# A change to a kernel

A Trainium2 kernel in Tile. Each change is traced through the code before it is run; then its result is given, and at the end why.

## The inputs

The reference program's inputs, by name, type and shape:

~~~text
x: float32 [4096, 512]
adj: int32 [4096, 4096]
L0_gnn_W: float32 [8, 512, 64]
L0_gnn_a: float32 [8, 128, 1]
L1_gnn_W1: float32 [8, 512, 64]
L1_gnn_a1: float32 [8, 128]
L1_gnn_Wo: float32 [512, 512]
L1_gnn_ao: float32 [1024]
L1_gnn_lin1_w: float32 [512, 1024]
L1_gnn_lin1_b: float32 [1024]
L1_gnn_lin2_w: float32 [1024, 512]
L1_gnn_lin2_b: float32 [512]
~~~

## The kernel

This version passes the check below. Parts that the changes do not touch are left out, as marked.

~~~python
import heapq
import math
from contextlib import ExitStack
import concourse.bass as bass
import concourse.tile as tile
from concourse import mybir
from concourse.bass import ts
from concourse.masks import make_identity
from concourse._compat import with_exitstack
F32 = mybir.dt.float32
BF16 = mybir.dt.bfloat16
I32 = mybir.dt.int32
# ... lines 13 to 17 left out
PSUM = bass.MemoryType.PSUM
DRAM = bass.MemoryType.DRAM
P = 128
N = 4096
F = 512
NT = N // P
NB = 512
NBLK = N // NB
NJ = NB // P
FC = F // P
# ... lines 28 to 35 left out
HS = 8
DM = 64
HN = P // 2
GC = 6
GB = 5
KW = 512
FAR = -1e30
WIDE = 21
HD = DM + 1
DB = 2
DW = 4
# ... lines 47 to 50 left out
RATE = 0.00195312 / (sum((i + 1) ** -0.5 for i in range(N)) / N) ** 2
# ... lines 52 to 62 left out
class Part:
    def __init__(self, t):
# ... lines 65 to 70 left out
        while j < self.top:
            lim = min(self.top, (j // 1024 + 1) * 1024)
            lam, k = 0.0, j
            while k < lim:
# ... lines 75 to 82 left out
        lam = sum(rate(top, j) for j in range(N))
        k = 8
        while tail(lam, k) > 2e-6:
            k += 8
        self.k = k
        lams = [
            sum(rate(n, j) for n in range(top + h * HN, top + (h + 1) * HN) for j in range(N))
# ... lines 90 to 92 left out
        self.n = room(sum(lams))
# ... lines 94 to 96 left out
        assert self.off > 0 and self.chunks[0] + self.chunks[1] >= self.n
    def units(self):
# ... lines 99 to 101 left out
        for _ in range(steps - 1):
            assert a + size <= self.off and b - size >= self.chunks[0]
            out.append(([(a, size), (b - size, size)], list(range(size)), list(range(size, 2 * size))))
            a, b = a + size, b - size
        assert b - a <= GC
# ... lines 107 to 137 left out
):
# ... lines 139 to 142 left out
    const = ctx.enter_context(tc.tile_pool(name="const", bufs=1))
    dram = ctx.enter_context(tc.tile_pool(name="dram", bufs=1, space=DRAM))
    ident = const.tile([P, P], F32, name="ident")
    make_identity(nc, ident)
    ones = const.tile([P, P], F32, name="ones")
    nc.gpsimd.memset(ones, 1.0)
# ... lines 149 to 162 left out
    def row_of(rows, h, lo, n):
        flat = rows.rearrange("a b -> (a b)")
        return flat[h * N + lo : h * N + lo + n].partition_broadcast(P)
    def load_projection(pool, st, w, a):
# ... lines 167 to 171 left out
        with tc.tile_pool(name=f"wload_{st.name}", bufs=2) as wp:
# ... lines 173 to 181 left out
    def project(sb, ps, st, proj, src, t):
        w_sb, wa = proj
        hs, dm = st.heads, st.dim
        xt = sb.tile([P, FC, P], F32, name="xt")
        pt = ps.tile([P, FC, P], F32, name="pt")
        for c in range(FC):
            nc.tensor.transpose(pt[:, c, :], src[:, ts(c, P)], ident)
        nc.scalar.copy(xt, pt)
        ph = ps.tile([P, hs, dm], F32, name="ph")
        for c in range(FC):
            nc.tensor.matmul(ph, xt[:, c, :], w_sb[:, c], start=(c == 0), stop=(c == FC - 1))
        pa = ps.tile([P, 2, hs], F32, name="pa")
        for c in range(FC):
            nc.tensor.matmul(pa, xt[:, c, :], wa[:, c], start=(c == 0), stop=(c == FC - 1))
# ... lines 196 to 198 left out
        nc.scalar.copy(h_sb[:, :, :dm], ph)
# ... lines 200 to 202 left out
    def to_rows(sb, ps, cols, rows, hs):
        flat = cols.rearrange("p h t -> p (h t)")
        total = hs * NT
        for lo in range(0, total, P):
            n = min(P, total - lo)
            pr = ps.tile([P, P], F32, name="pr")
            nc.tensor.transpose(pr[:n, :], flat[:, lo : lo + n], ident)
            rsb = sb.tile([P, P], F32, name="rsb")
            nc.vector.tensor_copy(rsb[:n, :], pr[:n, :])
            nc.sync.dma_start(rows[lo : lo + n, :], rsb[:n, :])
    def row_shifts(st, first):
        hs = st.heads
        with tc.tile_pool(name=f"mx_{st.name}", bufs=1) as big, tc.tile_pool(
            name=f"mx2_{st.name}", bufs=2
        ) as sb, tc.tile_pool(name=f"mxp_{st.name}", bufs=2, space=PSUM) as ps:
# ... lines 218 to 265 left out
    def column_sums(pool, ps, st, hsb):
# ... lines 267 to 269 left out
        for lo in range(0, w, step):
            pc = ps.tile([P, step], F32, name="pc")
            for c in range(NT):
                nc.tensor.matmul(
                    pc, ones, hsb[:, c, lo : lo + step], start=(c == 0), stop=(c == NT - 1)
# ... lines 275 to 278 left out
        tiles = []
# ... lines 280 to 306 left out
            lg = sb.tile([P, G, NB], F32, name="lg")
# ... lines 308 to 324 left out
        mv = sb.tile([P, NJ, 2], F32, name="mv")
# ... lines 326 to 336 left out
    def heads_attention(st, first, nxt, proj_of, finish):
        hs, dm, w = st.heads, st.dim, st.width
        with ExitStack() as pools:
            big = pools.enter_context(tc.tile_pool(name=f"big_{st.name}", bufs=1))
            proj = load_projection(big, nxt, *proj_of)
# ... lines 342 to 344 left out
            ps = pools.enter_context(tc.tile_pool(name=f"ps_{st.name}", bufs=1, space=PSUM))
            hsb = load_h(big, st)
            cs = column_sums(big, ps, st, hsb).rearrange("p (h w) -> p h w", h=hs)
            for b in range(NBLK):
                masks = load_mask(sb, sb, b, first)
                num = big.tile([P, NJ, hs, w], F32, name="num")
                for h in range(hs):
# ... lines 352 to 364 left out
                    for j in range(NJ):
                        nc.tensor.transpose(po[:, j, :w], ot[:, ts(j, P)], ident[:w, :w])
                    nc.scalar.copy(num[:, :, h, :], po[:, :, :w])
                o = big.tile([P, NJ, F], F32, name="o")
                for j in range(NJ):
# ... lines 370 to 373 left out
                    nc.gpsimd.tensor_mul(fix, cs, none[:, :, None].to_broadcast([P, hs, w]))
# ... lines 375 to 377 left out
                    nc.gpsimd.tensor_mul(
                        o[:, j, :].rearrange("p (h o) -> p h o", h=hs),
                        nj[:, :, :dm],
                        rd[:, :, None].to_broadcast([P, hs, dm]),
                    )
                finish(sb, o, b)
                for j in range(NJ):
                    project(sb, ps, nxt, proj, o[:, j, :], b * NJ + j)
# ... lines 386 to 390 left out
        tiles = [o[:, j, :] for j in range(NJ)]
# ... lines 392 to 397 left out
    with tc.tile_pool(name="pre1", bufs=1) as big, tc.tile_pool(name="pre", bufs=3) as sb, \
            tc.tile_pool(name="prep", bufs=2, space=PSUM) as ps:
        proj = load_projection(big, st0, w0, a0)
        for t in range(NT):
            xr = sb.tile([P, F], F32, name="xr")
            nc.sync.dma_start(xr, x[ts(t, P), :])
            project(sb, ps, st0, proj, xr, t)
# ... lines 405 to 410 left out
    with tc.tile_pool(name="big_l2", bufs=1) as big, tc.tile_pool(name="sb_l2", bufs=2) as sb, \
            tc.tile_pool(name="wk_l2", bufs=2) as wk, \
            tc.tile_pool(name="acc_l2", bufs=1, space=PSUM) as pacc, \
            tc.tile_pool(name="ps_l2", bufs=1, space=PSUM) as ps:
# ... lines 415 to 423 left out
        nc.tensor.transpose(pb, l1b_r, ident[:HC, :HC])
# ... lines 425 to 428 left out
        for c in range(FC):
            for k in range(NT):
                nc.tensor.matmul(
                    pcs[:, c : c + 1], hsb[:, k, ts(c, P)], ones[:, :1],
# ... lines 433 to 436 left out
        for b in range(NBLK):
# ... lines 438 to 452 left out
            for i in range(G):
                nc.tensor.matmul(den, ones, total[:, i, :], start=(i == 0), stop=(i == G - 1))
# ... lines 455 to 509 left out
):
    nc = tc.nc
    pts = parts()
    for n, p in enumerate(pts):
        p.first = sum(q.n for q in pts[:n])
        p.at = sum(q.blocks for q in pts[:n])
    total = sum(p.n for p in pts)
    blocks_ = sum(p.blocks for p in pts)
# ... lines 518 to 520 left out
    const = ctx.enter_context(tc.tile_pool(name="sconst", bufs=1))
    layers = ctx.enter_context(ExitStack())
    lists_ = layers.enter_context(tc.tile_pool(name="slists", bufs=1, side="right"))
    dram = ctx.enter_context(tc.tile_pool(name="sdram", bufs=1, space=DRAM))
    nc.scalar.preload_act_table_set("natural_log_exp_and_others")
    ident = const.tile([P, P], F32, name="s_ident")
    make_identity(nc, ident)
    ident_b = const.tile([P, P], BF16, name="s_identb")
    nc.vector.tensor_copy(ident_b, ident)
    half_b = const.tile([P, P], BF16, name="s_halfb")
    nc.vector.tensor_scalar(half_b, ident, 0.5, None, op0=OP.mult)
    ones_w = const.tile([P, P], F32, name="s_ones")
    nc.gpsimd.memset(ones_w, 1.0)
    ones = ones_w[:, 0:1]
# ... lines 535 to 552 left out
    class Stage2:
        def __init__(self, name, heads, dim, dest_first):
            self.name, self.heads, self.dim, self.dest_first = name, heads, dim, dest_first
            self.row = F + heads if heads > 1 else F + 2
            self.part = HF + heads // 2
            self.wide = HF + heads
            self.table = dram.tile([N + 1, self.row], F32, name=f"table_{name}")
# ... lines 560 to 563 left out
            self.xparts = lists_.tile([P, FC, NT], F32, name=f"xparts_{name}")
# ... lines 565 to 568 left out
    def by_head(a):
        n = a.shape[-1] // HD * HD
        if len(a.shape) == 2:
# ... lines 572 to 612 left out
    def turn_in(sb, ps, st, src, t):
        pt = ps.tile([P, FC, P], F32, name="pt", tag="ph")
        for c in range(FC):
            nc.tensor.transpose(pt[:, c, :], src[:, ts(c, P)], ident)
        xt = sb.tile([P, FC, P], F32, name="xt")
        for c in range(FC):
            nc.scalar.activation(
                xt[:, c, :], pt[:, c, :], AF.Copy, accum_out=st.xparts[:, c, t : t + 1]
            )
        return xt
    def project_half(ps, st, columns, j, n=P):
        ph = ps.tile([P, st.wide], F32, name="ph")
        for c in range(FC):
            nc.tensor.matmul(ph[:n], columns(c), st.w[:, c, j], start=(c == 0), stop=(c == FC - 1))
        return ph
    def project_in(ps, st, columns, n=P):
        return [project_half(ps, st, columns, j, n) for j in range(2)]
    def part_out(st, hrow, ph, j, t, n=P):
        hs = st.heads
        part = HF + hs // 2 if hs > 1 else HF + j
        at = j * st.part if hs > 1 else 1 + j * HF
        nc.scalar.copy(hrow[:n, at : at + part], ph[:n, :part])
        if t < NT:
            m = hs // 2 if hs > 1 else 1 - j
            if m:
                nc.scalar.copy(st.s[:, t, j * m : (j + 1) * m], ph[:, st.wide - m :])
    def project_out(sb, st, halves, t, n=P):
        hs = st.heads
        hrow = sb.tile([P, F + HS], F32, name="hrow")[:n, : st.row]
        if hs == 1:
            nc.scalar.copy(hrow[:, 0:1], ones[:n])
        for j, ph in enumerate(halves):
            part = HF + hs // 2 if hs > 1 else HF + j
            at = j * st.part if hs > 1 else 1 + j * HF
            nc.scalar.copy(hrow[:, at : at + part], ph[:n, :part])
        nc.sync.dma_start(st.table[t * P : t * P + n, :], hrow)
        st.hrow = hrow
        if t < NT:
            for j, ph in enumerate(halves):
                m = hs // 2 if hs > 1 else 1 - j
                if m:
                    nc.scalar.copy(st.s[:, t, j * m : (j + 1) * m], ph[:, st.wide - m :])
    def split_s(sb, st, lo, n):
        shape = [P, n, 2, st.heads]
        s2 = sb.tile([P, 8, 2, HS], F32, name="s2")[:, :n, :, : st.heads]
        nc.vector.tensor_tensor(
            s2,
            st.s[:, lo : lo + n, None, :].to_broadcast(shape),
            half[:, None, :, None].to_broadcast(shape),
# ... lines 662 to 668 left out
    def row_of_s(diag, ps, st):
        per = min(st.heads, 4)
        for lo in range(0, st.heads, per):
            for h in range(per):
                nc.scalar.activation(diag[:, lo + h], ident, AF.Copy, scale=st.s[:, 0, lo + h : lo + h + 1])
            pr = ps.tile([P, 4, P], F32, name="pr", tag="ph")[:, :per]
            nc.tensor.matmul(pr, ones_w, diag[:, lo : lo + per], start=True, stop=True)
            nc.scalar.copy(st.s_row[:, lo : lo + per], pr)
    def project_mean(sb, ps, st, xsum, mrow):
        pm = ps.tile([P, FC], F32, name="pm", tag="ph")
# ... lines 679 to 682 left out
        for j, ph in enumerate(project_in(ps, st, lambda c: mean[:, c : c + 1], 1)):
            nc.scalar.copy(mrow[:, j * st.part : (j + 1) * st.part], ph[:1, : st.part])
    def mean_of_all_but(pool, ps, st, t):
        rest = pool.tile([P, 2, FC], F32, name="rest_mean")
        for i, (lo, hi) in enumerate(((0, t), (t + 1, NT))):
            if lo < hi:
                nc.vector.tensor_reduce(rest[:, i], st.xparts[:, :, lo:hi], AX.X, OP.add)
# ... lines 690 to 694 left out
        mrow = pool.tile([1, F + HS], F32, name="mrow")[:, : st.row]
        if st.heads == 1:
            nc.scalar.copy(mrow[:, 0:1], ones[:1])
        for j, ph in enumerate(halves):
            part = HF + st.heads // 2 if st.heads > 1 else HF + j
            at = j * st.part if st.heads > 1 else 1 + j * HF
            nc.scalar.copy(mrow[:, at : at + part], ph[:1, :part])
        return mrow
    def finish_mean(ps, st, mrow):
        lo = 0 if st.heads > 1 else 1
        mid = st.row // 2
        for a, b in ((lo, mid), (mid, st.row)):
            pm = ps.tile([P, st.wide], F32, name="ph")
# ... lines 708 to 710 left out
    def edge_constants(big):
# ... lines 712 to 737 left out
        before = big.tile([P, P], F32, name="before")
# ... lines 739 to 743 left out
        after = big.tile([P, P], F32, name="after")
# ... lines 745 to 755 left out
        def by_parts(name, of, rows=slice(0, P), rest=None):
            out_ = big.tile([P, len(pts)], F32, name=name)
            if rest is not None:
                nc.gpsimd.memset(out_, rest)
            v = 0
            while v < len(pts):
                e = v
                while e < len(pts) and of(pts[e]) == of(pts[v]):
                    e += 1
                nc.gpsimd.memset(out_[rows, v:e], float(of(pts[v])))
# ... lines 766 to 771 left out
        rooms = {
            "n": by_parts("room_n", lambda p: 2 * p.chunks[0] * P),
            "all": by_parts("room", lambda p: p.n * P),
# ... lines 775 to 777 left out
    class Clock:
# ... lines 779 to 783 left out
        def tick(self, cost):
            end = self.now + cost
            self.spare = min(self.spare + 1.5 * cost, 4.0)
            while True:
                if self.due and self.due[0][0] <= end:
                    at, _, fn, args = heapq.heappop(self.due)
# ... lines 790 to 799 left out
    def find_edges(big, sb, ps, pk, constants, clock, between):
        frac, places, iota_e, iota_k, row1, own_b, before, values, mids, ends_at, rooms = constants
# ... lines 802 to 813 left out
        while heavy or light:
            turns_ += heavy[:1] + light[:2]
            heavy, light = heavy[1:], light[2:]
        assert sorted(turns_) == list(range(nv))
        tiles = []
# ... lines 819 to 841 left out
        def fill(i):
# ... lines 843 to 846 left out
            for j in [a] + list(range((a // KW + 1) * KW, b, KW)):
                e, w = min(b, (j // KW + 1) * KW), j // KW
                out_ = key[:, j - w0_ : e - w0_]
                ways = [(half_b, sgs[pts[v].t, 0]), (ident_b, sgs[pts[v].t, 1])]
                for i_, (of, sg) in enumerate(ways):
                    nc.tensor.matmul(out_, of, sg[:, j % HW : j % HW + e - j], start=(i_ == 0), stop=False)
                nc.tensor.matmul(out_, places[:, w], frac[:, j % KW : j % KW + e - j], start=False, stop=True)
            clock.spare -= 1.29 * (b - a) / 1024
        def front(v, lst):
# ... lines 856 to 862 left out
            nc.scalar.activation(signs, lst, AF.Sign, bias=values["under"], accum_out=balance[:, 0:1])
            nc.scalar.activation(
                signs[:, :more], lst[:, :more], AF.Sign, bias=values["under"], accum_out=balance[:, 1:2]
            )
            nc.scalar.activation(qs[:, :wide], lst, AF.Identity, bias=values[2048.0], scale=2048.0)
# ... lines 868 to 887 left out
        def middle(v, qs, lim, off):
# ... lines 889 to 896 left out
            nc.scalar.activation(middles[:, v : v + 1], prs, AF.Identity, bias=lim[:, 0:1], scale=-2.0)
            nc.scalar.activation(qs[:, k:], prs, AF.Identity, bias=off, scale=-1.0)
# ... lines 899 to 901 left out
            nc.scalar.activation(far, iota_e[:, :wide], AF.Square, bias=middles[:, v : v + 1], scale=2.0)
# ... lines 903 to 905 left out
            shape = [P, 2, k + 1]
            nc.gpsimd.tensor_mul(q2, qs[:, None, :].to_broadcast(shape), half[:, :, None].to_broadcast(shape))
# ... lines 908 to 918 left out
        waiting, using, side, comparing = [], [], [], []
# ... lines 920 to 924 left out
        def back(v, rhs, rest, lo, per):
# ... lines 926 to 929 left out
            nc.tensor.matmul(
                pl, ident_b, own_b[:, None, kmax - k :].to_broadcast([P, m, k + 2]), start=True, stop=False
            )
            last = None
            for block, groups, chunks in blocks_in(p, lo, m):
                for of, w in ((rhs, k + 2), (rest, k + 1)):
# ... lines 936 to 938 left out
                    last = pl[:, chunks, :w], s1[:, ts(p.at + block, P)], of[:, groups, :w]
# ... lines 940 to 943 left out
        def settle(lo, hi):
            if lo == hi:
                return
            assert found.issuperset(range(lo, hi))
# ... lines 948 to 952 left out
        def settle_all():
            lo = settled[0]
            while lo < settled[1] and lo in found:
                lo += 1
            hi = settled[1]
            while hi > lo and hi - 1 in found:
# ... lines 959 to 965 left out
        def picks(v, lo, per, pl):
# ... lines 967 to 972 left out
            shape, cost = [P, m, k], 0.07 + m * k / 960
            nc.vector.tensor_tensor(
                sel, iota_k[:, lo : lo + m, : MORE + p.k], pl[:, :, k : k + 1].to_broadcast(shape), op=OP.is_equal
# ... lines 976 to 987 left out
        def step():
            one = side.pop(0)
            cost = next(one, None)
            if cost is not None:
                side.append(one)
                clock.tick(cost)
        def maxima(v, cand):
            p, at = pts[v], 0
            while done[0] < len(windows) and windows[done[0]][0] == v:
                i = done[0]
                _, w0_, a, b = windows[i]
# ... lines 999 to 1008 left out
                while signed and signed[0][0] <= i + 2:
                    sign(*signed.pop(0)[1:])
        def rounds(n, v, cand):
            p = pts[v]
            k, more = p.k, p.more
            size = cand.shape[1]
            skip = sum(n_ <= 8 for _, n_ in p.segs)
# ... lines 1016 to 1035 left out
        for g, (v, _, a, _) in enumerate(windows):
# ... lines 1037 to 1041 left out
        for t, h in [stream.pop(0) for _ in range(2)]:
# ... lines 1043 to 1055 left out
        for _ in range(2):
            load(*stream.pop(0))
        between(-1)
        while signed[0][0] <= 3:
# ... lines 1060 to 1062 left out
        for n, v in enumerate(turns_):
# ... lines 1064 to 1066 left out
            while len(lists) > 2 or any(8 * len(pts[q].segs) > 128 for q in lists if size > 128):
# ... lines 1068 to 1075 left out
        while side or clock.due or clock.idle:
# ... lines 1077 to 1082 left out
        assert settled[0] == settled[1]
# ... lines 1084 to 1089 left out
        pt = ps.tile([P, nv], F32, name="pt_n", tag="small")
        nc.tensor.matmul(pt[:1], ones, counts, start=True, stop=True)
        full = big.tile([1, nv], F32, name="full")
        nc.vector.tensor_tensor(full, pt[:1], rooms["all"][:1], op=OP.is_gt)
# ... lines 1094 to 1131 left out
    def both_runs(a, u, base=0):
        (one, n), (two, m) = u.runs
        assert n == m and two > one
# ... lines 1135 to 1141 left out
    def units_of(order):
        units = []
        for t in order:
# ... lines 1145 to 1159 left out
    class Attention:
        def __init__(self, st, gp, wk, pacc, ps, sb=None):
            self.st, self.gp, self.wk, self.pacc, self.ps, self.sb = st, gp, wk, pacc, ps, sb
            self.s, self.ls, self.acc, self.seen = {}, {}, {}, {}
        def gather(self, u):
            u.g = self.gp()
            if u.t == 0:
                nc.gpsimd.dma_start(
                    u.g[:, : u.n, : self.st.row],
# ... lines 1169 to 1171 left out
            for k, c in enumerate(u.chunks):
                nc.gpsimd.indirect_dma_start(
                    out=u.g[:, k, : self.st.row],
# ... lines 1175 to 1180 left out
        def spread(self, t):
            st, hs = self.st, self.st.heads
            base, n = parts_of(t)[0].first, sum(p.n for p in parts_of(t))
            for name, of in (("s", self.s), ("ls", self.ls)):
                of[t] = self.sb.tile([P, WIDE, hs], F32, name=f"{name}{hs}", tag=name, bufs=3)[:, :n]
            def scores(p, lo):
                pss = self.ps.tile([P, 20, 3, hs], F32, name="pss")
                m = min(20, p.n - lo)
                nc.tensor.matmul(
                    pss[:, :m], ident_b,
                    hole[:, p.first + lo : p.first + lo + m, :, None].to_broadcast([P, m, 3, hs]),
# ... lines 1192 to 1202 left out
            def collect(lo, pss):
                nc.vector.tensor_reduce(
                    self.s[t][:, lo : lo + pss.shape[1]], pss.rearrange("p m a h -> p m h a"), AX.X, OP.add
# ... lines 1206 to 1242 left out
        def scores(self, u):
# ... lines 1244 to 1248 left out
            d = by_head(u.g[:, : u.n])[:, :, :, DM] if hs > 1 else u.g[:, : u.n, F + 1 : self.st.row]
# ... lines 1250 to 1274 left out
        def weights_of_first(self, u):
            d = u.g[:, : u.n, F + 1]
            low = self.sb.tile([P, GC], F32, name="low", bufs=2)[:, : u.n]
            nc.scalar.activation(low, d, AF.Exp, scale=0.2)
            u.w = self.sb.tile([P, GC, P], F32, name="w0", bufs=2)
            for k in range(u.n):
                nc.scalar.activation(u.w[:, k], self.st.s_row[:, 0], AF.Exp, scale=0.8, bias=d[:, k : k + 1])
# ... lines 1282 to 1293 left out
        def add(self, u):
            self.scale(u)
            self.sum(u)
        def scale(self, u):
# ... lines 1298 to 1300 left out
            if u.first:
                left = [sum(p.chunks[h] for p in pts if p.t == u.t) for h in range(2)]
# ... lines 1303 to 1308 left out
            if whole_:
                k = n // 2
                assert u.slots == [list(range(k)), list(range(k, n))]
                shape = [P, 2, k, HN]
                nc.vector.tensor_tensor(
                    sm[:, :n].rearrange("p (g k) w -> p g k w", g=2),
                    iota_n.rearrange("p (g w) -> p g w", g=2)[:, :, None, :].to_broadcast(shape),
                    both_runs(nl, u)[:, :, :, None].to_broadcast(shape),
                    op=OP.is_equal,
                )
            for g, slots in enumerate(u.slots):
                of_g = iota_n[:, g * HN : (g + 1) * HN]
                if hs > 1 and slots and not whole_:
                    k, n_ = slots[0], len(slots)
                    c = u.chunks[k]
                    assert u.chunks[k : k + n_] == list(range(c, c + n_))
                    shape = [P, n_, HN]
                    nc.vector.tensor_tensor(
                        sm[:, at : at + n_],
                        of_g[:, None, :].to_broadcast(shape),
                        nl[:, c : c + n_, None].to_broadcast(shape),
# ... lines 1330 to 1341 left out
            if hs > 1:
                body = u.g[:, :n].rearrange("p n (h w) -> p (n h) w", w=HD)[:, :, :DM]
                wp = u.wp[:, :n].rearrange("p n h -> p (n h)")
                nc.vector.tensor_mul(body, body, wp[:, :, None].to_broadcast(body.shape))
        def sum(self, u):
            if u.t == 0:
                return self.add_first(u)
            hs, n, todo, sm = self.st.heads, u.n, u.todo, u.sm
            if u.first:
                self.acc[u.t] = self.pacc.tile([P, 2, F], F32, name="acc")
            acc, part = self.acc[u.t], self.st.part
            if hs > 1:
                halves = u.g[:, :n].rearrange("p n (j w) -> p (n j) w", j=2)
                ways = [(acc[:, j, :part], lambda k, j=j: halves[:, 2 * k + j]) for j in range(2)]
            else:
                ways = [
                    (acc[:, 0, : HF + 1], lambda k: u.g[:, k, : HF + 1]),
                    (acc[:, 1, 1 : HF + 1], lambda k: u.g[:, k, HF + 1 : F + 1]),
                ]
            for m in sorted({x[0] for x in todo}):
                for out_, rows in ways:
                    for i, g, k, slot, start, stop in todo:
                        if i == m:
                            nc.tensor.matmul(
                                out_[g * HN : (g + 1) * HN], sm[:, slot], rows(k), start=start, stop=stop
                            )
# ... lines 1368 to 1375 left out
        def normal(self, sb, t, o=None):
            if o is None:
                o = sb.tile([P, F], F32, name="o")
            acc, rd = self.acc.pop(t), self.st.rd[:, t]
            if self.st.heads > 1:
                shape = [P, 2, HS // 2, DM]
                nc.vector.tensor_tensor(
                    o.rearrange("p (j h w) -> p j h w", j=2, w=DM),
                    by_head(acc[:, :, : self.st.part])[:, :, :, :DM],
                    rd.rearrange("p (j h) -> p j h", j=2)[:, :, :, None].to_broadcast(shape),
# ... lines 1386 to 1392 left out
    class First:
        def __init__(self, at, sb, pacc, turns):
            self.at, self.st, self.sb, self.pacc, self.turns = at, at.st, sb, pacc, turns
            self.total = sb.tile([P, 2, at.st.part], F32, name="total0", bufs=1)
            self.rows, self.w, self.asked, self.made, self.sorted, self.summed = {}, {}, 0, 0, 0, 0
            self.step, self.since = -DW, {}
            self.acc = None
        def ask(self):
            while self.asked < min(self.summed + DW, NT):
                rows = self.rows[self.asked] = self.sb.tile([P, F + HS], F32, name="rows0", bufs=DW)
                nc.sync.dma_start(rows, self.st.table[ts(self.turns[self.asked], P), :])
                self.since[self.asked] = self.step
                self.asked += 1
        def make(self, step=0):
            b = self.made
            self.step = step
            if b == min(self.summed + DW, NT) or step - self.since[b] < REST:
                return
            self.made += 1
            rows = by_head(self.rows[b])
            d = rows[:, :, DM]
            d8 = self.sb.tile([P, HS], F32, name="d8", bufs=2)
            w = self.w[b] = self.sb.tile([P, HS, P], F32, name="w0", bufs=DW)
            nc.scalar.activation(d8, d, AF.Copy, scale=0.8)
            nc.scalar.activation(d, d, AF.Exp, scale=0.2)
            for h in range(HS):
                nc.scalar.activation(w[:, h], self.st.s_row[:, h], AF.Exp, scale=0.8, bias=d8[:, h : h + 1])
            for h in range(HS):
                nc.scalar.activation(rows[:, h, :DM], rows[:, h, :DM], AF.Copy, scale=rows[:, h, DM : DM + 1])
        def sort_out(self):
            b = self.sorted
            if b == self.made:
                return
            self.sorted += 1
            w = self.w[b]
            nc.vector.scalar_tensor_tensor(
                w, w, 1.0, mask0[:, self.turns[b], None, :].to_broadcast([P, HS, P]), op0=OP.max, op1=OP.mult
            )
        def add(self, n):
            acc = self.acc = self.pacc.tile([P, 2, F], F32, name="acc")
            lo, hi = self.summed, min(self.summed + n, self.sorted)
            self.summed = hi
            for b in range(lo, hi):
                rows, w = self.rows.pop(b), self.w.pop(b)
                for j in range(2):
                    for k in range(HS // 2):
                        h = j * HS // 2 + k
                        nc.tensor.matmul(
                            acc[:, j, k * HD : (k + 1) * HD], w[:, h], rows[:, h * HD : (h + 1) * HD],
                            start=(b == lo and k == 0), stop=(b == hi - 1 and k == HS // 2 - 1),
                        )
            self.begun = lo == 0
            self.ask()
        def take(self):
            if self.acc is None:
                return
            part = self.acc[:, :, : self.st.part]
            if self.begun:
                nc.vector.tensor_copy(self.total, part)
            else:
                nc.vector.tensor_add(self.total, self.total, part)
            self.acc = None
            if self.summed == NT:
                self.at.acc[0] = self.total
    def elu(sb, o):
        ex = sb.tile([P, F], F32, name="ex")
        nc.scalar.activation(ex, o, AF.Relu, scale=-1.0)
        nc.scalar.activation(ex, ex, AF.Exp, scale=-1.0)
        return lambda: nc.vector.scalar_tensor_tensor(o, ex, -1.0, o, op0=OP.add, op1=OP.max)
    def layernorm(sb, y):
        bs = sb.tile([P, 6], F32, name="bs")
        nc.vector.bn_stats(bs, y)
        mv = sb.tile([P, 2], F32, name="mv")
        nc.vector.bn_aggr(mv, bs)
        rs = sb.tile([P, 2], F32, name="rstd")
        lg, r = rs[:, 0:1], rs[:, 1:2]
        nc.scalar.activation(lg, mv[:, 1:2], AF.Ln, bias=eps)
        nc.scalar.activation(r, lg, AF.Exp, scale=-0.5)
        def rest():
            nc.vector.scalar_tensor_tensor(lg, mv[:, 1:2], EPS, r, op0=OP.add, op1=OP.mult)
            nc.vector.scalar_tensor_tensor(lg, lg, -0.5, r, op0=OP.mult, op1=OP.mult)
            nc.vector.scalar_tensor_tensor(r, lg, 1.5, r, op0=OP.add, op1=OP.mult)
            nc.vector.tensor_scalar(y, y, mv[:, 0:1], r, op0=OP.subtract, op1=OP.mult)
        return rest
    def heads_layer(gp, wk, sb, pp, st, nxt, fetch, finish, clear):
        many = [t for i in range(8) for t in (2 + i, NT // 2 - i)][: NT // 2 - 1]
        order = [t for pair in zip(range(NT - 1, NT // 2, -1), many) for t in pair] + [1]
        assert sorted(order) == list(range(1, NT))
        units = units_of(order)
        units[-1:] = units[-1].cut(units[-1].n - 2)
        units[:1] = units[0].cut(2)
        groups = [(1, 1), (2, 6), (8, 8), (16, 8), (24, 8)]
        with tc.tile_pool(name=f"ha_{st.name}", bufs=2, space=PSUM, reuse_waits="tile") as pacc, \
                tc.tile_pool(name=f"hp_{st.name}", bufs=1, space=PSUM, reuse_waits="tile") as one, \
                tc.tile_pool(name=f"hq_{st.name}", bufs=2, space=PSUM, reuse_waits="tile") as ps, \
                tc.manual_schedule():
# ... lines 1489 to 1496 stand in the diff
                at.gather(u)
            for t in order[:2]:
                extra[t] = fetch(t)
            for _ in range(DW):
                first.make()
                first.sort_out()
            first.add(DW)
            first.take()
            for t in order[:2]:
                at.spread(t)()
            at.weights(units[0])
            def divide_first():
                at.inverse(sb, 0)
                o = at.normal(sb, 0, spare())
                finish(o, 0, extra.pop(0))()
                return norm, 0, o, lambda: None
            def spare():
                return first.sb.tile([P, F + HS], F32, name="rows0", bufs=DW)[:, :F]
            def divide(t):
                at.inverse(sb, t)
                o = at.normal(sb, t)
# ... lines 1518 to 1524 stand in the diff
            def rows(t, halves):
                project_out(pp, nxt, halves, t)
                out_.add(t)
                if t == 0:
                    return row, 0
                lo, n = next((lo, n) for lo, n in groups if lo <= t < lo + n)
                return (split, lo, n) if out_.issuperset(range(lo, lo + n)) else None
            def row(t):
                row_of_s(first.sb.tile([P, HS, P], F32, name="w0", bufs=DW), ps, nxt)
            def split(lo, n):
                split_s(pp, nxt, lo, n)
            def run(of):
                mine = [way for way in ways if way[0] is of]
                for way in ([w for w in mine if w[1] != 0] or mine)[:1]:
                    ways.remove(way)
# ... lines 1540 to 1563 stand in the diff
                        resting = i + 2
# ... lines 1565 to 1594 stand in the diff
    late = layers.enter_context(tc.tile_pool(name="late", bufs=1, side="right"))
    st0.s_row = st1.s_row = late.tile([P, HS, P], F32, name="s_row")
    with ExitStack() as pools:
        big = pools.enter_context(tc.tile_pool(name="eb", bufs=1))
        sb = pools.enter_context(tc.tile_pool(name="es", bufs=2))
        ps = pools.enter_context(tc.tile_pool(name="ep", bufs=1, space=PSUM))
        pp = pools.enter_context(tc.tile_pool(name="eq", bufs=2, space=PSUM))
        pk = pools.enter_context(tc.tile_pool(name="ek", bufs=2, space=PSUM))
        constants = edge_constants(big)
        clock = Clock()
        xsum = big.tile([P, F], F32, name="xsum")
        def weigh(steps, gap, lag):
            for i, make in enumerate(steps):
                clock.later(i * gap, lambda make=make: clock.later(lag, make()))
        xrs = {}
        def ask0(t):
            if t < NT:
                xrs[t] = sb.tile([P, F], F32, name="xr")
                nc.sync.dma_start(xrs[t], x[ts(t, P), :])
        def turn0(t):
            xr = xrs.pop(t)
            pt = pp.tile([P, FC, P], F32, name="pt", tag="ph")
            for c in range(FC):
                nc.tensor.transpose(pt[:, c, :], xr[:, ts(c, P)], ident)
            xt = sb.tile([P, FC, P], F32, name="xt")
            nc.scalar.copy(xt, pt)
            if t == 0:
                nc.gpsimd.tensor_copy(xsum, xr)
            elif t < NT - 1:
                nc.gpsimd.tensor_add(xsum, xsum, xr)
            if t == NT - 2:
                clock.idle.append((clock.now + 2.0, 2.3, mean_of_most, ()))
            ask0(t + 2)
            clock.idle.append((clock.now + 2.0, 1.95, half0, (t, xt, 0)))
        def mean_of_most():
            clock.mrow = sb.tile([1, F + HS], F32, name="mrow", bufs=1)[:, : st0.row]
            project_mean(sb, pp, st0, xsum, clock.mrow)
        def half0(t, xt, j):
            ph = project_half(pp, st0, lambda c: xt[:, c, :], j)
            clock.later(1.5, out0, t, ph, j)
            if j == 0:
                clock.idle.append((clock.now + 0.5, 1.95, half0, (t, xt, 1)))
        def out0(t, ph, j):
            if j == 0:
                clock.hrow = sb.tile([P, F + HS], F32, name="hrow")
            part_out(st0, clock.hrow, ph, j, t)
            if j == 0:
                return
            nc.sync.dma_start(st0.table[ts(t, P), :], clock.hrow)
            if t % 8 == 7:
                clock.later(0.5, split_s, sb, st0, t - 7, 8)
            if t == 0:
                clock.later(1.0, row_of_s, sb.tile([P, HS, P], F32, name="diag", bufs=1), pp, st0)
            if t == NT - 1:
                st0.hrow = clock.hrow
                clock.later(0.5, lambda: finish_mean(pp, st0, clock.mrow))
            else:
                clock.idle.append((clock.now, 0.95, turn0, (t + 1,)))
        def mask_of_0(c):
            raw = sb.tile([P, 8, P], I32, name="raw0", bufs=1)
            nc.sync.dma_start(raw, adj_t[c * 8 * P : (c + 1) * 8 * P, 0:P].rearrange("(c p) n -> p c n", p=P))
            clock.later(4.0, lambda: nc.vector.tensor_scalar(mask0[:, ts(c, 8)], raw, 0.5, None, op0=OP.is_gt))
        def between(n):
            if n in (6, 9, 12, 15):
                mask_of_0((n - 6) // 3)
            if n < 0:
                clock.later(5.0, weigh, load_projection(big, sb, st0, w0, a0), 1.4, 2.8)
                clock.later(12.0, ask0, 0)
                clock.later(12.0, ask0, 1)
                clock.idle.append((clock.now + 18.0, 0.95, turn0, (0,)))
            if n == 14:
                steps = load_projection(late, sb, st1, w1, a1)
                clock.later(20.0, weigh, steps, 4.0, 3.0)
            if n == 22:
                steps = load_projection(late, sb, st2, wo, ao)
                clock.later(20.0, weigh, steps, 4.0, 3.0)
        find_edges(big, sb, ps, pk, constants, clock, between)
    keep = ctx.enter_context(tc.tile_pool(name="lk", bufs=GT, reuse_waits="tile"))
    wk = ctx.enter_context(tc.tile_pool(name="lw", bufs=3, reuse_waits="tile"))
    sb = ctx.enter_context(tc.tile_pool(name="ls", bufs=2, reuse_waits="tile"))
    pp = layers.enter_context(tc.tile_pool(name="lp", bufs=2, side="right", reuse_waits="tile"))
    more = layers.enter_context(tc.tile_pool(name="lg", bufs=GB - GT, side="right", reuse_waits="tile"))
    whole = layers.enter_context(tc.tile_pool(name="lf", bufs=1, side="right", reuse_waits="tile"))
    turns = [0]
    def gp():
        turns[0] += 1
        return (keep if (turns[0] - 1) % GB < GT else more).tile([P, GC, F + HS], F32, name="g")
    def fetch0(t, xr=None):
        if xr is None:
# ... lines 1684 to 1686 left out
    def finish0(o, t, xr):
        nc.vector.tensor_add(o, o, xr)
        norm = layernorm(sb, o)
        def rest():
            norm()
            nc.sync.dma_start(x1_d[ts(t, P), :], o)
        return rest
    heads_layer(gp, wk, sb, pp, st0, st1, fetch0, finish0, True)
    heads_layer(gp, wk, sb, pp, st1, st2, lambda t, xr=None: None, lambda o, t, _: elu(sb, o), False)
    with tc.tile_pool(name="ta", bufs=2, space=PSUM, reuse_waits="tile") as pacc, \
            tc.tile_pool(name="tp", bufs=1, space=PSUM, reuse_waits="tile") as ps, tc.manual_schedule():
# ... lines 1698 to 1701 left out
        assert sorted(sum(blocks, [])) == list(range(NT))
        order = [t for block in blocks for t in block]
        units = units_of(order)
        units[:1] = units[0].cut(2)
        at = Attention(st2, lambda: keep.tile([P, GC, F + HS], F32, name="g"), wk, pacc, ps)
# ... lines 1707 to 1723 left out
        def turn(t, o):
            b = next(b for b, block in enumerate(blocks) if t in block)
            j, nb = blocks[b].index(t), len(blocks[b])
            if j == 0:
                while any(r[0] in firsts and r[1] == b - 2 for r in ready):
                    piece()
                hts[b] = big.tile([P, FC, NB], F32, name="sht", bufs=2)
            pt = ps.tile([P, FC, P], F32, name="pt")
            for c in range(FC):
                nc.tensor.transpose(pt[:, c, :], o[:, ts(c, P)], ident)
            nc.scalar.copy(hts[b][:, :, ts(j, P)], pt)
# ... lines 1735 to 1750 left out
        def piece():
            close()
            of, *what = ready.pop(0)
            of(*what)
        def close():
            while open_:
# ... lines 1757 to 1763 left out
        def left_sums(a11, a12, a21, a22, names, shape):
            s1_, s2_, s4_ = (big.tile(shape, F32, name=name) for name in names)
# ... lines 1766 to 1771 left out
        def right_sums(b11, b12, b21, b22, names, shape):
            t1_, t2_, t4_ = (big.tile(shape, F32, name=name) for name in names)
# ... lines 1774 to 1787 left out
        def quarters(a, b):
            wide = len(blocks[b]) * HN
            half_ = a.shape[1] // 2
# ... lines 1791 to 1825 left out
        def first1(b, ks, own):
            if ks[0] == 0:
                hids[b] = big.tile([P, HC, NB], F32, name="shid")
                shape = [P, 2, NB // 2]
# ... lines 1830 to 1853 left out
        def first3(b, ks, own):
# ... lines 1855 to 1857 left out
            def rest():
                _, c12, c21, c22 = own["hid"]
# ... lines 1860 to 1909 left out
        def second3(b, r, own):
# ... lines 1911 to 1913 left out
            def rest():
                xr = own[1].rearrange("p (j f) -> p j f", j=2)
                plus(own[0][:, HF:], own[0][:, HF:], y_[:, :HF])
                plus(xr, xr, x_[:, None, :HF].to_broadcast([P, 2, HF]))
# ... lines 1918 to 1932 left out
        for last, block in zip(blocks, blocks[1:]):
            chunks = sum(size_of(u) for u in units if u.t in block)
            pace.update((t, 4 * len(last) / chunks) for t in block)
        due, folded = 0.0, None
        for i, u in enumerate(units):
            if i == 2:
                pb = ps.tile([P, HC], F32, name="pt")
                nc.tensor.transpose(pb, l1b_r, ident[:HC, :HC])
                nc.vector.tensor_copy(l1b, pb)
            pos = order.index(u.t)
# ... lines 1943 to 1953 left out
            if u.first and pos > 0:
                at.inverse(sb, order[pos - 1])
# ... lines 1956 to 1959 left out
            if u.first and pos > 0:
                folded = order[pos - 1], fold(order[pos - 1])
            due = min(due + size_of(u) * pace[u.t], 5.0)
            while due >= 1 and ready:
# ... lines 1964 to 1967 left out
        at.inverse(sb, order[-1])
        turn(order[-1], fold(order[-1]))
# ... lines 1970 to 1972 left out
        pf = ps.tile([P, FC, P], F32, name="pt")
        nc.tensor.matmul(pf[:1, 0, 0:1], worst[:, 0:1], ones, start=True, stop=True)
        nc.vector.tensor_copy(flag, pf[:1, 0, 0:1])
        while ready:
# ... lines 1977 to 1986 left out
):
# ... lines 1988 to 1991 left out
    full = nc.values_load(flag[0:1, 0:1], min_val=0, max_val=P, skip_runtime_bounds_check_because="a sum of 128 zeros and ones")
    with tc.If(full > 0):
        dense_path(tc, x, adj, adj_t, *rest)
def kernel(**inputs):
# ... lines 1996 to 2016 left out
    for name, a in host.items():
        a = np.ascontiguousarray(a)
        arrays[f"in_{name}_dram"] = a
        args.append(
            nc.dram_tensor(f"in_{name}_dram", a.shape, mybir.dt.from_np(a.dtype), kind="ExternalInput").ap()
        )
    args.append(nc.dram_tensor("out_0_dram", (N, F), F32, kind="ExternalOutput").ap())
# ... lines 2024 to 2027 left out
~~~

## The check

Each version is built for the chip and then run in the instruction-level simulator with its race detector on. The run must end, and the outputs must be finite and agree with the reference within bounds. A version can fail by a data race, a semaphore race, a deadlock, NaN or inf, wrong values, a read of memory that it has not written, or a refusal by the build. The simulator fills memory that was never written with NaN and refuses most reads of bytes that still belong to an earlier tile. Tile gives a tile its slot at its first write; tiles of one tag take their slots in the order in which the code first writes them, while other ready work may be reordered; a deadlock over slots is found when the kernel is built.

## Change 1, to the kernel above

~~~diff
--- before.py
+++ after.py
@@ -1489,8 +1489,12 @@
             at = Attention(st, gp, wk, pacc, one, whole)
             extra = {}
             if clear:
-                for _ in range(GB):
-                    nc.vector.memset(gp().rearrange("p k f -> p (k f)").bitcast(BF16), 0.0)
+                for i in range(GB):
+                    g = gp().rearrange("p k f -> p (k f)")
+                    if i % 3:
+                        nc.vector.memset(g, 0.0)
+                    else:
+                        nc.scalar.activation(g, ones.to_broadcast(g.shape), AF.Copy, scale=0.0)
             first = First(at, whole, pacc, order[:-1] + [0, 1])
             first.ask()
             for u in units[:GB]:
@@ -1518,7 +1522,16 @@
                 return norm, t, o, finish(o, t, extra.pop(t))
             def norm(t, o, rest):
                 rest()
-                xt = turn_in(pp, ps, nxt, o, t)
+                pt = ps.tile([P, FC, P], F32, name="pt", tag="ph")
+                for c in range(FC):
+                    nc.tensor.transpose(pt[:, c, :], o[:, ts(c, P)], ident)
+                return turned, t, pt
+            def turned(t, pt):
+                xt = pp.tile([P, FC, P], F32, name="xt")
+                for c in range(FC):
+                    nc.scalar.activation(
+                        xt[:, c, :], pt[:, c, :], AF.Copy, accum_out=nxt.xparts[:, c, t : t + 1]
+                    )
                 return project, t, xt
             def project(t, xt):
                 return rows, t, project_in(ps, nxt, lambda c: xt[:, c, :])
@@ -1540,24 +1553,36 @@
                     nxt_ = of(*way[1:])
                     if nxt_:
                         ways.append(nxt_)
+                    return True
+                return False
+            def make_room():
+                while sum(way[0] is norm for way in ways) > 1:
+                    while run(rows):
+                        pass
+                    while run(turned):
+                        pass
+                    run(norm)
             ways, out_, resting = [], set(), None
             for i, u in enumerate(units):
                 pos = order.index(u.t)
                 spread = None
                 if u.first and pos + 2 < NT - 1:
                     spread = at.spread(order[pos + 2])
-                    extra[order[pos + 2]] = fetch(order[pos + 2])
-                run(project)
                 if i + 1 < len(units):
                     at.weights(units[i + 1])
                 taken = u.first and first.sorted - first.summed >= min(DB, NT - first.summed) > 0
                 if i > 0:
                     first.make(i)
+                late_split = [way for way in ways if way[0] is split]
+                run(turned)
+                run(rows)
+                run(row)
                 held = None
                 at.scale(u)
                 first.take()
                 if taken:
                     first.add(DB)
+                    make_room()
                     held = divide(order[pos - 1]) if pos > 0 else None
                     if first.summed == NT:
                         extra[0] = fetch(0, spare())
@@ -1565,30 +1590,33 @@
                 at.sum(u)
                 if i + GB < len(units):
                     at.gather(units[i + GB])
-                late_split = [way for way in ways if way[0] is split]
-                run(rows)
-                run(row)
                 if first.sorted < first.made - 1 or first.made == NT:
                     first.sort_out()
-                run(norm)
+                if not run(project):
+                    run(norm)
                 if held:
                     ways.append(held)
                 elif u.first and pos > 0:
+                    make_room()
                     ways.append((divide, order[pos - 1]))
                     run(divide)
                 if i == resting:
                     ways.append(divide_first())
                 if spread:
                     spread()
+                    extra[order[pos + 2]] = fetch(order[pos + 2])
                 if late_split:
                     run(split)
             assert resting and resting < len(units) - 4
-            assert all(way[0] is split for way in ways)
+            make_room()
             ways.append((divide, order[-1]))
             run(divide)
+            while any(way[1] != order[-1] for way in ways if way[0] in (norm, turned)):
+                for of in (project, rows, row, split, norm, turned):
+                    run(of)
             mrow = mean_of_all_but(pp, ps, nxt, order[-1])
             while ways:
-                for of in (project, rows, row, split, norm, divide):
+                for of in (project, rows, row, split, norm, turned, divide):
                     run(of)
                     if of is rows and len(out_) == NT:
                         finish_mean(ps, nxt, mrow)
~~~

### Trace

**1. The hunks in order.**
- Clear loop: five `g` tiles (tag `g`, pools `keep`/`more`). i = 1, 2, 4 use an fp32 VectorE memset. i = 0, 3 use a ScalarE `AF.Copy` of `ones` with `scale=0.0`.
- `turn_in` is split into `norm` (writes `pt`, PSUM tag `ph`) and `turned` (reads `pt`, writes `xt` and `nxt.xparts`).
- `run` returns a bool. `make_room` is new.
- Unit loop: `turned`, `rows`, `row` come early. Step "P" is one of `project` or `norm`. `fetch` moves to the end.
- `late_split` is taken earlier.
- Tail: `make_room`, a loop before `mean_of_all_but`, and `turned` in the final loop.

**2. Clear loop.** Each `g` is [128, 6·520] = [128, 3120] fp32. `ones` is `ones_w[:, 0:1]`, memset to 1.0, so the source broadcasts [P, 1] to [P, 3120] in SBUF and 1.0·0.0 = 0. The Trainium skill's ScalarE page gives 64K as the free-dim limit in SBUF, so 3120 fits. All 12480 bytes per partition are cleared in each slot, as with the bf16 view. The five calls still walk `(turns[0] - 1) % GB` through 0..4. Closed.

**3. PSUM slots of tag `ph`.** `ps` is `hq_` with `bufs=2`. Users in the unit loop are `pt` (one slot, from `norm` until `turned`), the two halves of `project_in` (two slots, until `rows`), and `row_of_s`, whose slot is freed by its own copy. Before the change `turn_in` wrote and read `pt` in one call, so a live `pt` never met another item. Question: can a `pt` now be live when `project_in` takes two slots? Without `make_room`, an iteration drains one `turned` and one `rows`, and P then adds one item (1 or 2 slots). The next iteration drains it. That pattern closes at two slots at most.

**4. `make_room` at its two sites in the unit loop.** It acts only when more than one `norm` is queued. It runs all `rows`, all `turned`, then one `norm`, so it leaves one `pt` live. In the `elif` branch it stands after P, and the next allocation follows the next `run(turned)`: one `pt`, closed. In the `taken` branch it stands before P. One `pt` is live, then `if not run(project): run(norm)` runs:
- With a `project` queued: 1 + 2 = 3 tiles on 2 slots.
- Without one: `norm` runs and two `pt` are live. The next iteration's single `run(turned)` frees one and queues a `project`. P then takes 2 beside the remaining `pt`: 3 tiles again, unless another `make_room` comes between.

In the unit loop the fault therefore needs two queued norms at a `taken` step.

**5. Does the backlog arise?** The pipeline now needs two P steps per target tile, one for `norm` and one for `project`. The rate is weighted by (i+1)^-0.5 with mean 0.00195, so an average tile of 128 rows has about 1024 edges. Tile 31 has about half of that, 5 to 6 chunks with its margin, which is one unit of `GC = 6`. Tile 16 has about 7 chunks, two units. Tile 2 has about 16, three units. The exact sizes are in left-out lines, so these are estimates. `order` starts 31, 2, 30, 16, 29, 3, 28, 15. Pairs such as (30, 16) have 3 units and need 4 P steps.

**6. The loop by hand.** Estimated first units: tile 2 at i = 2, 30 at 5, 16 at 6, 29 at 8, 3 at 9, 28 at 12, 15 at 13, 27 at 15, 4 at 16, 26 at 19, 14 at 20, 25 at 22, 5 at 23.
- i = 2: norm31 queued. i = 3: P = norm31. i = 4: turned31, P = project31. i = 5: rows31, norm2 queued.
- i = 6: P = norm2, norm30 queued. i = 8: P = norm30, norm16 queued. i = 9: P = project30, norm29 queued; two norms.
- i = 15: P = project3, queue {28, 15}. i = 16: P = norm28, queue {15, 27}. i = 19: P = project15, queue {27, 4}. i = 20: P = norm27, queue {4, 26}. i = 21: project27.
- i = 22, first unit of tile 25: rows27. Two norms are queued.

`taken` needs `first.sorted - first.summed >= 2`. About one block is made per unit and two are consumed per `add`, with 28 blocks left after the initial four, so `taken` recurs about 14 times across these first units. If it holds at 22, `make_room` runs norm4 and P runs norm26. At i = 23 `turned` consumes pt4 and P is project4, with pt26 still live. `REST` is not printed, so the exact iteration is uncertain, but the backlog recurs with each three-unit pair.

**7. Is the third tile a cycle?** The second half of project4 must wait for pt26, whose last reader is `turned` at i = 24, later in the code. TensorE stays at that matmul. If `manual_schedule` keeps the whole code order, the slot is never released. If only each engine's order is kept, ScalarE might reach `turned`; of `spread()`, which comes in between, part is left out. This alone is likely but not proved.

**8. SBUF tiles held by a queued norm.** `layernorm` allocates `mv` and `rstd` from `sb` (`bufs=2`), both held until `norm` calls `rest()`. `make_room` leaves one norm before each ordinary `divide`, so two are live there: closed. Tile 0 is different: `if i == resting: ways.append(divide_first())` has no `make_room` before it. Step 6 shows queues of two norms after a first unit. If that holds at `resting`, the third `mv` is first written by `bn_aggr` on VectorE, while its slot waits for a `norm()` whose `tensor_scalar` is later on VectorE itself. Under `manual_schedule` VectorE keeps its code order, so that would be a true cycle even with engines free to run ahead of each other.

**9. Remaining places.** `fetch` for `order[pos + 2]` still precedes its `extra.pop` three first units later. `row` still follows `rows`. `xt` is written by `turned` before `project` reads it. `nxt.xparts` of every tile but the last is filled before `mean_of_all_but`, since the added loop runs until no other `norm` or `turned` is left. In both tail loops `project` runs before `rows` and `norm`, and `turned` is last. Each pass drains its rows before norm, and its pt before the next pass: closed, given `make_room` cleared or left one `pt`. If `make_room` leaves a `pt`, though, `project` comes before `turned` in the first tail pass, the same three-tile pattern when a project is queued.

**10. Weighing.** Values and clearing look right. The weak point is slots: `make_room` before P leaves a `pt` live beside a two-slot `project_in`, and `divide_first` can ask for a third `mv`. Both need a backlog of norms, which light one-unit tiles produce. The forecast is a slot deadlock found at the build. Doubt remains over unseen unit counts, `REST`, and how strictly the manual order is kept.

Verdict before the run: it deadlocks (chance of passing: 24 in 100).

### Result

The version deadlocked.

~~~text
DeadlockException: Deadlock detected!
Tile mv_8776 (needed by I-8777, InstBNStatsAggregate from kernel.py::1466) is waiting for a slot of tag 'mv' (without tag= or offset=, a tile's tag is its name) of pool 'ls' (bufs=2); all of that tag's slots are held by mv_8581, mv_8765.
Tile rows0_9270 (needed by I-9271, InstDMACopy from kernel.py::1403) is waiting for a slot of tag 'rows0' (without tag= or offset=, a tile's tag is its name) of pool 'lf' (bufs=4); all of that tag's slots are held by rows0_8771, rows0_9264, rows0_9266, rows0_9268.
Tile g_8815 (needed by I-8818, InstDMACopy from kernel.py::1173) is waiting for a slot of tag 'g' (without tag= or offset=, a tile's tag is its name) of pool 'lg' (bufs=1); all of that tag's slots are held by g_8460.
If the tiles on a line above must be live at the same time, raise bufs= for their tag or give some of them another tag.
  line 2052, in kernel: with tile.TileContext(nc) as tc:
~~~

## Trying a fix

Step 8 of the trace found this fault. `mv_8776` at `bn_aggr` is likely tile 0's from `divide_first`, `mv_8581` and `mv_8765` belong to two queued norms, and `rows0_9270` and `g_8815` wait behind it. `divide_first` needs `make_room` before it. The `ph` hazards of steps 4 and 9 need mending too.

~~~diff
--- before.py
+++ after.py
@@ -1556,10 +1556,11 @@
                     return True
                 return False
+            def drain():
+                while any(way[0] in (rows, turned, project) for way in ways):
+                    for of in (rows, turned, project):
+                        run(of)
             def make_room():
                 while sum(way[0] is norm for way in ways) > 1:
-                    while run(rows):
-                        pass
-                    while run(turned):
-                        pass
+                    drain()
                     run(norm)
             ways, out_, resting = [], set(), None
@@ -1593,5 +1594,5 @@
                 if first.sorted < first.made - 1 or first.made == NT:
                     first.sort_out()
-                if not run(project):
+                if not any(way[0] is turned for way in ways) and not run(project):
                     run(norm)
                 if held:
@@ -1602,4 +1603,5 @@
                     run(divide)
                 if i == resting:
+                    make_room()
                     ways.append(divide_first())
                 if spread:
@@ -1612,7 +1614,10 @@
             ways.append((divide, order[-1]))
             run(divide)
-            while any(way[1] != order[-1] for way in ways if way[0] in (norm, turned)):
-                for of in (project, rows, row, split, norm, turned):
+            last = ways.pop()
+            while ways:
+                drain()
+                for of in (row, split, norm):
                     run(of)
+            ways.append(last)
             mrow = mean_of_all_but(pp, ps, nxt, order[-1])
             while ways:
~~~

Every new `mv` now meets at most one queued norm, tile 0's included. `drain` runs rows, then turned, then project, so `ph` never needs a third slot and one `xt` at most waits for its project. The tail finishes every other tile before the last, which keeps `finish_mean` on the last `hrow`. The remaining risk is a wait through left-out allocations or a race that the deadlock hid; the printed counts all close, which weighs more. Chance of passing: 77 in 100.

The patched version passed the check.

The run confirms that no slot deadlock is left, and the build and the values pass; the patched version was not run on a chip. The patch cures the fault. `make_room()` before `divide_first()` answers the message; the new `drain`, the guard on `turned` and the tail loop were not tested alone. It also moves work: `drain` runs queued projects at once, and the tail finishes every other tile before the last tile's `norm`.

## Why change 1 failed

The deciding rule is in the code: tag `mv` has two slots, and the `rest()` that `layernorm` returns still reads `mv`, so each queued `norm` holds one until it runs. Before the change every unit called `run(norm)`, whether or not a project had run, and then left at most one new norm in the queue, so tile 0's extra entry made at most two. After it, `if not run(project):` makes `norm` wait for a unit without a project.

On a chip. The build stops while the instructions are being ordered, so no program exists and nothing reaches a chip.

The trace in hindsight. Step 8 decided it: it named the missing `make_room` before `divide_first`, the third `mv`, and `norm()` coming later on VectorE. The backlog of two norms at `resting`, which step 8 left conditional, is settled by the two held slots. That the waiting tile is tile 0's is shown by `rows0_8771`, numbered just before `mv_8776`: `divide_first` takes its `o` from tag `rows0` through `spare()`. One detail is false, without effect: step 9 says that `turned` is last in both tail loops, but in the second `divide` follows it.

Steps 5 and 6 rested on estimated unit counts, step 6 also on the unprinted `REST`. The three-tile `ph` pattern of steps 4 and 7 is not named by the message and stays open as a fault of the failing version. Step 9 asks for a queued project, yet a `pt` left by `norm` is enough by the code: the first tail pass can write a second `pt`, and `turned` then frees only one before `project` asks for two slots. The patched version skips project and norm while a `turned` is queued, and empties the other tiles' work before the second tail loop, so neither pattern is left in its printed code.

To carry over. When a change makes queued work drain less often, count for each tag the tiles that waiting items still hold at every place that adds an item, including one-off insertions such as `divide_first`, and drain first wherever the new item could need more slots than the tag has.
